# A change to a kernel

A Trainium2 kernel in raw Bass. Each change is traced through the code before it is run; then its result is given, and at the end why.

## The inputs

From the reference program:

~~~python
kernel_name = 'mk_prb_d4_jaxref_r8_2ae51d'
~~~

The reference program's inputs, by name, type and shape:

~~~text
L0_attn_x: float32 [16, 256, 128]
L0_attn_log_A: float32 [128, 64]
L0_attn_B_param: float32 [128, 64]
L0_attn_C_param: float32 [128, 64]
L0_attn_D_param: float32 [128]
L0_attn_log_dt: float32 [128]
L0_attn_ln_gamma: float32 [128]
L0_attn_ln_beta: float32 [128]
L0_attn_W_out: float32 [128, 128]
L0_attn_b_out: float32 [128]
L0_ffn_ln_scale: float32 [128]
L0_ffn_ln_bias: float32 [128]
L0_ffn_gate_w: float32 [8, 128]
L0_ffn_Wg: float32 [8, 128, 256]
L0_ffn_Wu: float32 [8, 128, 256]
L0_ffn_Wd: float32 [8, 256, 128]
L0_ffn_sWg: float32 [128, 256]
L0_ffn_sWu: float32 [128, 256]
L0_ffn_sWd: float32 [256, 128]
L1_attn_Wq: float32 [128, 128]
L1_attn_Wk: float32 [128, 128]
L1_attn_Wv: float32 [128, 128]
L1_attn_Wo: float32 [128, 128]
L1_attn_bo: float32 [128]
L1_ffn_w_gate: int32 [384, 128]
L1_ffn_w_up: int32 [384, 128]
L1_ffn_w_down: int32 [128, 384]
L2_attn_Wq: float32 [128, 128]
L2_attn_bq: float32 [128]
L2_attn_Wk: float32 [128, 128]
L2_attn_bk: float32 [128]
L2_attn_Wv: float32 [128, 128]
L2_attn_bv: float32 [128]
L2_attn_Wo: float32 [128, 128]
L2_attn_bo: float32 [128]
L2_ffn_w1_w: float32 [512, 128]
L2_ffn_w1_s: float32 [512]
L2_ffn_w2_w: float32 [512, 128]
L2_ffn_w2_s: float32 [512]
L2_ffn_h1_w: float32 [512, 512]
L2_ffn_h1_s: float32 [512]
L2_ffn_h2_w: float32 [512, 512]
L2_ffn_h2_s: float32 [512]
L2_ffn_w3_w: float32 [128, 512]
L2_ffn_w3_s: float32 [128]
L3_attn_Wq: float32 [128, 128]
L3_attn_Wk: float32 [128, 128]
L3_attn_Wv: float32 [128, 128]
L3_attn_Wo: float32 [128, 128]
L3_ffn_cn_w1: float32 [128, 128]
L3_ffn_cn_b1: float32 [128]
L3_ffn_cn_w2: float32 [128, 64]
L3_ffn_cn_b2: float32 [64]
L3_ffn_cn_w3: float32 [64, 32]
L3_ffn_cn_b3: float32 [32]
L3_ffn_cn_w4: float32 [32, 1]
L3_ffn_cn_b4: float32 [1]
L3_ffn_gc_w1: float32 [128, 64]
L3_ffn_gc_b1: float32 [64]
L3_ffn_gc_w2: float32 [64, 32]
L3_ffn_gc_b2: float32 [32]
L3_ffn_gc_w3: float32 [32, 1]
L3_ffn_gc_b3: float32 [1]
L3_ffn_adaptive_range: float32 [1]
~~~

## The kernel

This version passes the check below. Parts that the changes do not touch are left out, as marked.

~~~python
from contextlib import ExitStack
import concourse.bass as bass
from concourse import mybir
F32 = mybir.dt.float32
F16 = mybir.dt.float16
I32 = mybir.dt.int32
ALU = mybir.AluOpType
ACT = mybir.ActivationFunctionType
AX = mybir.AxisListType
P = 128
BATCH, SEQ, DM = 16, 256, 128
TILES = BATCH * SEQ // P
CHUNK = 512
NCH = BATCH * SEQ // CHUNK
TPC = CHUNK // P
NST = 64
NE = 8
INTER = 256
IT = INTER // P
HEADS, HD = 16, 8
NG = 4
EPS = 1e-5
ZEROS = 1024
MASKED = -60000.0
def sl(i, n):
    return bass.ds(i, n)
# ... lines 27 to 33 left out
    def sem(self, name):
        s = self.stage_sems.enter_context(self.nc.semaphore(name))
        self.used.append(s)
        return s
# ... lines 38 to 46 left out
    def sb(self, name, shape, dt=F32, ctx=None):
        return (ctx or self.ctx).enter_context(self.nc.sbuf_tensor(name, shape, dt))
# ... lines 49 to 51 left out
    z_ready, turned = k.sem(f"{tag}_z"), k.sem(f"{tag}_turned")
# ... lines 53 to 92 left out
XQ = 4
QT = TILES // XQ
PAIRS, N_EX = (NE + 1) * IT, NE + 1
CH = 8
STEPS = DM // CH
KD = 16
U32 = mybir.dt.uint32
TOKENS = BATCH * SEQ
ROW, SENT = DM + 16, DM + 2
BLOCKS = (2 * TOKENS + NE * (P - 1)) // P
# ... lines 103 to 112 stand in the diff
    w_hi = {n: sb(f"w_hi_{n}", [P, (NE + 1) * INTER], F16) for n in "gu"}
    w_lo = {n: sb(f"w_lo_{n}", [P, (NE + 1) * INTER], F16) for n in "gu"}
# ... lines 115 to 121 stand in the diff
    lags_i, lags = sb("lags_i", [P, 2, KD], I32), sb("lags", [P, 2, KD])
# ... lines 123 to 129 stand in the diff
    powers = powers_then_rows[:].rearrange("p (h c b) -> p h c b", h=2, b=KD)
    xg = powers_then_rows[:, 0:XR * TPC * SENT].rearrange("p (m b w) -> p m b w", m=XR, w=SENT)
# ... lines 132 to 135 left out
    v2, std2, s2 = sb("second_var", [P, TILES]), sb("second_std", [P, TILES]), sb("second_rstd", [P, TILES])
    gs, bias = sb("gate_scaled", [P, NE]), sb("gate_bias", [P, P])
    pr, first, second, tmp = (sb(f"gate_{n}", [P, TILES, NE]) for n in ("p", "first", "second", "tmp"))
    red, inv, top = sb("gate_red", [P, TILES]), sb("gate_inv", [P, TILES]), sb("gate_top", [P, 2, TILES])
    chosen = sb("gate_chosen", [P, TILES * NE], F16)
# ... lines 141 to 152 stand in the diff
    passed = scratch[0:1, 0:BLOCKS * NE].rearrange("p (b e) -> p b e", e=NE)
    sg, h = sb("ex_sg", [P, 2, CHUNK]), sb("ex_h_sb", [P, 3, IT, CHUNK])
    BLANK = BLOCKS * ROW // 4
    no_row = h[:].rearrange("p a b c -> p (a b c)")[:, 0:BLANK]
    ids, row_weight = sb("rows_back_to", [P, YR, TPC], U32), sb("rows_weight", [P, YR, TPC])
    xqh, xql = (xh[:, m * 2 * CHUNK:(m + 1) * 2 * CHUNK].rearrange("p (m t) -> p m t", m=2) for m in range(2))
    ysc = xl[:].bitcast(F32).rearrange("p (m b c) -> p m b c", m=YR, c=DM)
    st, mv, std, rstd = k.st, k.mv, k.std, k.rstd
# ... lines 161 to 163 left out
    ssm_in, gate_in, ln_in = k.sem("ssm_weights_in"), k.sem("gate_weights_in"), k.sem("ln_weights_in")
    gu_in = [k.sem(f"gate_up_in{m}") for m in range(2)]
    wds_in, wd_in, wout_in, rate_in, row_in = k.sem("shared_down_in"), k.sem("down_in"), k.sem("w_out_in"), k.sem("ssm_rate_in"), k.sem("ssm_row_in")
    const, ident_made, ids_set = k.sem("constants"), k.sem("ident_made"), k.sem("token_ids")
    stats_done, aggr_done, std_done = k.sem("n0_stats"), k.sem("n0_aggr"), k.sem("n0_std")
    rstd_done, z_ready, turned, xT_ready = k.sem("n0_rstd"), k.sem("n0_z"), k.sem("n0_turned"), k.sem("n0_xT")
    v2_done, std2_done, s2_done = k.sem("second_v"), k.sem("second_s"), k.sem("second_r")
# ... lines 171 to 173 left out
    k_stored, zero_set, rows_set = k.sem("ssm_stored"), k.sem("ssm_zeroed"), k.sem("stacked_rows_set")
# ... lines 175 to 177 left out
    slots_ready, map_ready = k.sem("slots_ready"), k.sem("map_ready")
    rows_blank, id_moved = k.sem("rows_blank"), k.sem("id_moved")
# ... lines 180 to 187 stand in the diff
    down_mm, acc_done = k.sem("ex_down"), k.sem("ex_acc")
    xg_in, q_turned = [k.sem(f"rows_in{m}") for m in range(XR)], k.sem("rows_turned")
# ... lines 190 to 196 stand in the diff
    lg = k.ps[:, LOGITS, 0:TILES * NE].rearrange("p (t e) -> p t e", e=NE)
    lg_parts = k.ps[:, LOGITS, 0:TILES * NE].rearrange("p (g c t e) -> p g c t e", g=2, c=4, e=NE)
    pick_rows = k.ident[:].rearrange("p (c f) -> p c f", f=32)[:, :, 0:NE]
# ... lines 200 to 204 left out
    def zt(t):
        return z[:, t, 0:DM]
# ... lines 207 to 214 stand in the diff
            xs = d["L0_attn_x"].rearrange("b (h p) d -> p (b h) d", p=P)
            def column(dst, src, sem):
                sp.dma_start(dst[:], src.rearrange("(p a) -> p a", a=1)).then_inc(sem, 16)
            def everywhere(dst, src, sem):
                sp.dma_start(dst[:], bass.AP(tensor=src.tensor, offset=src.offset, ap=[[0, P], [1, DM]])).then_inc(sem, 16)
            def load_x(q):
                sp.dma_start(k.x[:, q * QT:q * QT + QT, :], xs[:, q * QT:q * QT + QT, :]).then_inc(x_in[q], 16)
# ... lines 222 to 232 left out
            for n in "gu":
                sp.dma_start(wg[n][:, PARTS[0]], d["L0_ffn_sW" + n]).then_inc(gu_in[0], 16)
# ... lines 235 to 242 stand in the diff
                             d["L0_ffn_W" + n].rearrange("e p i -> p e i")).then_inc(gu_in[1], 16)
            for e in range(NE):
                sp.dma_start(wd[:, e * IT * DM:(e + 1) * IT * DM].rearrange("p (t d) -> p t d", t=IT),
                             d["L0_ffn_Wd"][e].rearrange("(t p) d -> p t d", p=P)).then_inc(wd_in, 16)
            sp.dma_start(w_out[:], d["W_outT"]).then_inc(wout_in, 16)
            sp.wait_ge(ids_set, 3)
            sp.dma_start(rows_in.rearrange("(p n) w -> p (n w)", p=P).rearrange("p (m w) -> p m w", m=4),
                         no_row.unsqueeze(1).to_broadcast([P, 4, BLANK])).then_inc(rows_blank, 16)
            sp.wait_ge(zero_set, 1)
            sp.dma_start(k.kpad[:, SEQ:KPAD], zero[:]).then_inc(k_stored, 16)
            sp.wait_ge(k_copied, 2)
            for j in range(4):
# ... lines 255 to 268 stand in the diff
                    sp.dma_start(yv[s, j], ysb[32 * j:32 * j + BATCH, s % 2]).then_inc(y_stored[s % 2], 16)
            def load_rows(q):
                if q >= XR:
                    sp.wait_ge(q_turned, q - XR + 1)
                    sp.wait_ge(ids_done, q - XR + 1)
# ... lines 274 to 284 stand in the diff
                if c >= 2:
                    sp.wait_ge(o_mm, c - 1)
                sp.dma_start(yc[:, c % 2].rearrange("d (b t) -> d b t", b=2),
                             k.yT[:, 2 * c:2 * c + 2, :]).then_inc(yc_in[c % 2], 16)
            load_y(0)
            for m in range(2):
# ... lines 291 to 328 stand in the diff
            pool.memset(k.ident16[:], 0.0).then_inc(const, 1)
            pool.memset(k.eps[:], EPS).then_inc(const, 1)
            pool.iota(lags_i[:, 0, :], pattern=[[-KD, KD]], base=SEQ - KD, channel_multiplier=0)
            pool.iota(lags_i[:, 1, :], pattern=[[-1, KD]], base=KD - 1, channel_multiplier=0).then_inc(const, 1)
            pool.iota(order_i[:], pattern=[[-1, NE]], base=NE, channel_multiplier=0).then_inc(const, 1)
            pool.wait_ge(const, 5)
            for m in (k.ident, k.ident16):
                pool.affine_select(out=m[:], in_=m[:], compare_op=ALU.not_equal, fill=1.0, base=0,
                                   pattern=[[-1, P]], channel_multiplier=1).then_inc(ident_made, 1)
# ... lines 338 to 340 left out
            pool.iota(marks_i[:, TILES:TILES + BLOCKS], pattern=[[1, BLOCKS]], base=0,
                      channel_multiplier=0).then_inc(ids_set, 1)
# ... lines 343 to 346 left out
            pool.tensor_copy(z[:, :, DM], marks_i[:, TILES + BLOCKS:]).then_inc(ids_set, 1)
            pool.memset(zero[:], 0.0).then_inc(zero_set, 1)
            pool.memset(z[:, :, SENT:], 0.0).then_inc(ids_set, 1)
            pool.memset(k.zero16[:], 0.0)
            pool.memset(ones16[:], 1.0).then_inc(const, 1)
            pool.memset(before[:], 1.0).then_inc(const, 1)
# ... lines 353 to 359 stand in the diff
                               base=0, pattern=[[0, 4], [-1, P]], channel_multiplier=1)
            pool.wait_ge(ids_set, 7)
            pool.wait_ge(z_ready, TILES)
            pool.wait_ge(rows_blank, 16)
            for n in range(2):
                pool.wait_ge(slots_ready, n + 1)
# ... lines 366 to 386 left out
        def _(act):
# ... lines 388 to 418 left out
            for c in range(NCH):
                at = slice(c * CHUNK, (c + 1) * CHUNK)
# ... lines 421 to 426 stand in the diff
                    act.wait_ge(h_ready, n - 1)
                act.activation(sg[:, n % 2, 0:cols], k.ps[:, GB[n % 2], 0:cols], ACT.Silu).then_inc(sg_ready, 1)
            act.wait_ge(k_mm, 1)
            for half in range(2):
                act.activation(kn[:, half, :], k.ps[:, KB[half], 0:SEQ], ACT.Copy).then_inc(k_copied, 1)
            def copy_y(s):
# ... lines 433 to 438 left out
                bank = k.ps[:, CB[m], :]
                back = bass.AP(tensor=bank.tensor, offset=bank.offset + SEQ - 1,
                               ap=[list(bank.ap[0]), [SEQ, 2], [-1, SEQ]])
                act.activation(ysb[:, m], back, ACT.Copy).then_inc(y_copied, 1)
            high_parts(1)
# ... lines 444 to 449 stand in the diff
                copy_y(s)
            def rows_high(q):
                cols = blocks(q) * P
                act.wait_ge(q_turned, q + 1)
                act.wait_ge(up_mm, (NCH + max(q - 1, 0)) * IT)
                act.activation(xqh[:, q % 2, 0:cols], k.ps[:, ROWS_B, 0:cols], ACT.Copy).then_inc(q_hi, 1)
            def copy_out(q):
# ... lines 457 to 459 left out
                for b in range(blocks(q)):
                    ins = act.activation(ysc[:, q % YR, b, :], k.ps[:, OB[q % 2], b * P:b * P + P], ACT.Copy,
                                         scale=row_weight[:, q % YR, b:b + 1])
                ins.then_inc(out_copied, 1)
            rows_high(0)
            for q in range(QUADS):
# ... lines 466 to 475 stand in the diff
                pe.wait_ge(step, 2)
                for half in range(2):
                    at = slice(64 * half, 64 * half + 64)
                    for n, a in enumerate((nr, cb)):
                        ins = pe.matmul(rates[at, n, :], a[at, :], k.ident[at, at], start=True, stop=True)
# ... lines 481 to 509 left out
            def kernel_sums():
# ... lines 511 to 520 left out
                for half in range(2):
                    for j in range(4):
                        o = k.ps[32 * j:32 * j + KD, KB[half], 0:SEQ].rearrange("p (c b) -> p c b", b=KD)[:, :, KD - 1]
                        row = (half * 4 + j) * KD
                        ins = pe.matmul(o, at_zero[:], d_row[:, row:row + KD], start=False, stop=True,
# ... lines 526 to 532 stand in the diff
                pe.matmul(totals, ones16[:, 0:P], chosen[:], start=True, stop=True, skip_group_check=True).then_inc(rank_mm, 1)
            def product(bank, n, it, c):
                at = slice(c * CHUNK, (c + 1) * CHUNK)
                own = slice(NE * INTER + it * P, NE * INTER + it * P + P)
                hi, lo = (part[n][:, own] for part in (w_hi, w_lo))
# ... lines 538 to 551 left out
            def down(g, own=None):
                if g >= NCH + 2:
                    pe.wait_ge(out_copied, g - NCH - 1)
                elif g >= 2:
                    pe.wait_ge(acc_done, g - 1)
                elif g == 1:
                    pe.wait_ge(slots_ready, 2)
# ... lines 559 to 589 stand in the diff
                ins.then_inc(o_mm, 1)
            turn_logits()
            kernel_sums()
            ranks()
            pe.wait_ge(w_lo_done, 2)
# ... lines 595 to 614 left out
            def quad(q, own, it):
                n = (NCH + q) * IT + it
                for name, bank, free, made in (("g", GB[n % 2], sg_ready, gate_mm), ("u", UB[n % 2], h_ready, up_mm)):
# ... lines 618 to 661 stand in the diff
            dve.memset(k.ps[:], 0.0)
            def statistics(q):
                dve.wait_ge(x_in[q], 16)
                for t in range(q * QT, q * QT + QT):
                    dve.bn_stats(st[:, t, :], k.x[:, t, :]).then_inc(stats_done, 1)
                dve.wait_ge(stats_done, q * QT + QT)
# ... lines 668 to 754 left out
            def slots():
# ... lines 756 to 772 left out
                for n, own in enumerate((first, second)):
                    link(dve.tensor_tensor(tmp[:], own[:], pos, ALU.mult))
                    link(dve.tensor_reduce(slot_f[:], tmp[:], AX.X, ALU.add))
                    dve.tensor_copy(slot[:, n, :], slot_f[:]).then_inc(slots_ready, 1)
                    dve.wait_ge(slots_ready, n + 1)
            def map_blocks():
# ... lines 779 to 794 stand in the diff
                    dve.wait_ge(rows_blank, 16)
                if g >= 3 and it == 0:
# ... lines 797 to 799 left out
                dve.tensor_tensor(h[:, g % 3, it, 0:cols], sg[:, n % 2, 0:cols], k.ps[:, UB[n % 2], 0:cols],
                                  ALU.mult).then_inc(h_ready, 1)
            def residual(c):
                at = slice(c * TPC, c * TPC + TPC)
# ... lines 804 to 811 stand in the diff
                dve.tensor_tensor(xc, xc, k.ps[:, OB[c % 2], :].rearrange("p (t c) -> p t c", c=P),
                                  ALU.add).then_inc(acc_done, 1)
            def add_out(c):
                dve.wait_ge(o_mm, c + 1)
                dve.wait_ge(x_plus, 2 * c + 2)
                xc = k.x[:, c * TPC:c * TPC + TPC, :]
                dve.tensor_tensor(xc, xc, k.ps[:, CB[1], :].rearrange("p (t c) -> p t c", c=P),
                                  ALU.add).then_inc(o_added, 1)
            def rows_low(q):
                cols = blocks(q) * P
                dve.wait_ge(q_hi, q + 1)
                if q >= YR:
                    dve.wait_ge(out_sent[q % YR], q // YR * TPC * 16)
                dve.tensor_tensor(xql[:, q % 2, 0:cols], k.ps[:, ROWS_B, 0:cols], xqh[:, q % 2, 0:cols],
# ... lines 826 to 838 stand in the diff
            def low_part(c):
                at = slice(c * CHUNK, (c + 1) * CHUNK)
# ... lines 841 to 846 left out
            pick(first, pr, top[:, 0, :])
            pick_second()
            gate_weights()
# ... lines 850 to 862 stand in the diff
                    map_blocks()
# ... lines 864 to 882 stand in the diff
    def __init__(self, k, tag, ctx):
        self.tag = tag
        self.qs, self.ks = k.stacked[tag]
# ... lines 886 to 888 left out
        self.hi = k.sb(f"{tag}_hi_sb", [P, HB, 2, CHUNK], F16, ctx=ctx)
        self.lo = k.sb(f"{tag}_lo_sb", [P, HB, 2, CHUNK], F16, ctx=ctx)
# ... lines 891 to 900 left out
def front(k, at, z_out, wq, wk, wv, aggregated):
    nc, tag = k.nc, at.tag
    aggr_done, std_done, rstd_done = k.sem(f"{tag}_aggr"), k.sem(f"{tag}_std"), k.sem(f"{tag}_rstd")
    z_ready, turned, xT_ready = k.sem(f"{tag}_z"), k.sem(f"{tag}_turned"), k.sem(f"{tag}_xT")
# ... lines 905 to 908 left out
    hi, lo, stored = at.hi, at.lo, at.stored
    with nc.Block() as block:
# ... lines 911 to 994 left out
        def _(sp):
# ... lines 996 to 999 left out
            def store(c):
                sp.wait_ge(lo_done, c * 2 + 2)
                for dst, n, high, low in ((at.qs, 0, slice(0, 2), 2), (at.ks, 1, slice(0, 3, 2), 1)):
# ... lines 1003 to 1005 left out
                    sp.dma_start(to[:, low, :], lo[:, c % HB, n, :]).then_inc(stored[c % HB], 16)
            for c in range(NCH):
                store(c)
                if c == 2:
                    sp.wait_ge(stored[0], 64)
# ... lines 1011 to 1017 stand in the diff
    s_in, v_set, blk_set = at.s_in, at.v_set, at.blk_set
# ... lines 1019 to 1024 left out
    t_in = [k.sem(f"{tag}_tin{m}") for m in range(2)]
# ... lines 1026 to 1029 left out
    with ExitStack() as st, nc.Block() as block:
# ... lines 1031 to 1052 left out
        def _(sp):
# ... lines 1054 to 1060 left out
            def load_k(batch):
                b, m = b_of(batch), batch[1]
                sp.wait_ge(t_mm, b * 12 + 1)
                src = at.of_batch(at.ks, b)
                sp.dma_start(kst[m][:], src).then_inc(t_in[m], 16)
            def load_q(batch):
                b, m = b_of(batch), batch[1]
                src = at.of_batch(at.qs, b)
# ... lines 1069 to 1071 left out
            def step(new, mid, old, done):
                if new is not None and not (isinstance(new[0], int) and new[0] == 0):
                    load_scores(new)
                if mid is not None:
                    b = b_of(mid)
                    load_k(mid)
                    sp.wait_ge(m_copied, b + 1)
                    sp.dma_start(at.qs[0:P:HD, 3, sl(b, 1), :].rearrange("c b t -> c (b t)"),
# ... lines 1080 to 1085 stand in the diff
                pool.tensor_tensor(k.x[:], k.x[:], bo[:].unsqueeze(1).to_broadcast([P, TILES, DM]),
                                   ALU.add).then_inc(bias_added, 1)
# ... lines 1088 to 1093 left out
            def keep_past(batch, g):
                b = b_of(batch)
                for n, blk in ((0, p0[:, g, :, 0:P]), (2, p1[:, g, :, :])):
                    pool.wait_ge(p_ready, 2 + b * 12 + g * 3 + n + 1)
                    pool.sem_inc(mask_turn, 1)
                    pool.affine_select(out=blk, in_=blk, compare_op=ALU.is_ge, fill=0.0, base=0,
                                       pattern=[[0, 4], [1, P]], channel_multiplier=-1).then_inc(p_masked, 1)
# ... lines 1101 to 1137 left out
            def values(batch, g):
                h, m = batch
                pe.wait_ge(p_ready, 2 + b_of(batch) * 12 + g * 3 + 3)
                pe.wait_ge(p_masked, b_of(batch) * 8 + g * 2 + 2)
                pe.wait_ge(cx_ready, b_of(batch) * NG + g + 2)
                for j in range(4):
                    o = k.ps[32 * j:32 * j + 32, PV_B, 0:SEQ]
                    pe.matmul(o, va[m][:, 0, 4 * g + j, :], p0[:, g, j, :], start=True, stop=False)
                    ins = pe.matmul(o[:, P:SEQ], va[m][:, 1, 4 * g + j, :], p1[:, g, j, :], start=False, stop=True)
                ins.then_inc(pv_mm, 1)
# ... lines 1148 to 1296 left out
    gate_mm, up_mm, sg_ready, h_ready = k.sem("f1_gate"), k.sem("f1_up"), k.sem("f1_silu"), k.sem("f1_h")
    down_mm, added, stats_done = k.sem("f1_down"), k.sem("f1_add"), k.sem("f1_stats")
# ... lines 1299 to 1384 left out
    prep, scaled = k.sem("l2_prep"), k.sem("l2_w3_and_bias")
# ... lines 1386 to 1388 left out
    a_mm, sg_ready, h_ready = k.sem("f2_a"), k.sem("f2_sg"), k.sem("f2_h")
    hi1_done, lo1_done = k.sem("f2_h1_hi"), k.sem("f2_h1_lo")
    b_mm, g1_done, hi2_done, lo2_done = k.sem("f2_b"), k.sem("f2_g1"), k.sem("f2_h2_hi"), k.sem("f2_h2_lo")
    c_mm, g2_done, d_mm, x_added = k.sem("f2_c"), k.sem("f2_g2"), k.sem("f2_d"), k.sem("f2_x")
    OUT_B, W_B = 4, (5, 6, 7)
    scale = 1.0 / float(HD) ** 0.5
# ... lines 1395 to 1497 left out
                    def silu(t):
                        act.wait_ge(a_mm, i * 8 + 2 * t + 1)
                        act.wait_ge(h_ready, i * 4 + t + 1)
                        act.activation(sg[:, t % 2, :], k.ps[:, t % 2, :], ACT.Silu,
                                       scale=w["s1"][:, t:t + 1]).then_inc(sg_ready, 1)
# ... lines 1503 to 1553 left out
                        dve.scalar_tensor_tensor(out=h1[:, t, :], in0=k.ps[:, 2 + t % 2, :], scalar=w["s2"][:, t:t + 1],
                                                 in1=sg[:, t % 2, :], op0=ALU.mult, op1=ALU.mult).then_inc(h_ready, 1)
# ... lines 1556 to 1626 left out
    for part, name in ((k.w_hi, "hi"), (k.w_lo, "lo")):
# ... lines 1628 to 1676 left out
GT = GC * TPC
def coupling(k, beta, z):
    nc, w = k.nc, k.w
    G = range(GROUPS)
# ... lines 1681 to 1685 left out
    out_ready, x_plus = [k.sem(f"c_out{g}") for g in G], [k.sem(f"c_xplus{g}") for g in G]
    x_final, stored = k.sem("c_x_final"), k.sem("out_stored")
    HT = GT // 2
# ... lines 1689 to 1832 left out
    k.beta, k.nbeta = k.sb("beta_b", [P, BATCH], ctx=c), k.sb("minus_beta", [P, BATCH], ctx=c)
    k.nalpha = k.sb("minus_alpha", [P, 1], ctx=c)
def layer3(k):
    w, beta = k.w, k.beta
# ... lines 1837 to 1845 left out
UPTO = 99
def layer1_weights(k, c, weight, everywhere):
# ... lines 1848 to 1853 left out
    weight(c, "f1_down", [P, KT1, DM], d["f1_downT"].rearrange("(t p) c -> p t c", p=P), I32)
def layer1(k, l2):
    w = k.w
    with ExitStack() as a:
# ... lines 1858 to 1864 stand in the diff
    with ExitStack() as ctx:
        k = Program(nc, ctx, dram, out)
        k.ps = ctx.enter_context(nc.psum_tensor("banks", [P, 8, 512], F32))
        k.x = k.sb("x_res", [P, TILES, DM])
        k.xT = k.sb("xnT", [P, BATCH * SEQ])
# ... lines 1870 to 1876 stand in the diff
        k.yT = nc.dram_tensor("conv_out", (DM, BATCH, SEQ), F32).ap()
        k.stacked = {tag: tuple(nc.dram_tensor(f"{tag}_{n}_stacked", (P, ROWS, BATCH, SEQ), F16).ap() for n in "qk")
                     for tag in ("at1", "at3")}
        k.w, k.loads, k.w_hi, k.w_lo = {}, [], {}, {}
        def weight(c, name, shape, src, dt=F32):
            k.w[name] = k.sb("w_" + name, shape, dt, ctx=c)
            k.loads.append((k.w[name][:], src))
        def column(c, name, src):
            weight(c, name, [P, 1], src.rearrange("(p a) -> p a", a=1))
        def everywhere(c, name, src):
            weight(c, name, [P, DM], bass.AP(tensor=src.tensor, offset=src.offset, ap=[[0, P], [1, DM]]))
        k.late = {}
        for layer, declare in ((1, lambda: layer1_weights(k, ctx, weight, everywhere)),
# ... lines 1890 to 1892 left out
            k.late[layer] = (ctx.enter_context(nc.semaphore(f"weights{layer}_arrived")), k.loads)
# ... lines 1894 to 1949 left out
~~~

## The check

Each version is built for the chip and then run in the instruction-level simulator with its race detector on. The run must end, and the outputs must be finite and agree with the reference within bounds. A version can fail by a data race, a semaphore race, a deadlock, NaN or inf, wrong values, a read of memory that it has not written, or a refusal by the build. The simulator fills memory that was never written with NaN and refuses most reads of bytes that still belong to an earlier tile.

## Change 1, to the kernel above

~~~diff
--- before.py
+++ after.py
@@ -103,10 +103,15 @@
 QUADS = -(-BLOCKS // TPC)
 NO_ROW = 2.0 * TOKENS
 XR, YR = 3, 4
-AHEAD = 6
+AHEAD = 3
+def set_stacked_rows(sp, k, tag, keys, done):
+    zeros = k.zero16[:, 0:SEQ].unsqueeze(1).to_broadcast([P, BATCH, SEQ])
+    sp.dma_start(k.stacked[tag][keys][:, 3], zeros).then_inc(done, 16)
+def set_stacked_ones(sp, k, tag, done):
+    ones = k.ones16[0:HEADS].unsqueeze(1).to_broadcast([HEADS, BATCH, SEQ])
+    sp.dma_start(k.stacked[tag][1][0:P:HD, 3], ones).then_inc(done, 16)
 def layer0(k, ctx):
     nc, d = k.nc, k.dram
-    k.late0 = [late for layer, late in k.late.items() if 0 < layer < UPTO]
     sb = lambda name, shape, dt=F32: k.sb(name, shape, dt, ctx=ctx)
     shared = sb("gate_up_then_toeplitz", [P, 2 * (NE + 1) * INTER])
     wg = {n: shared[:, m * (NE + 1) * INTER:(m + 1) * (NE + 1) * INTER] for m, n in enumerate("gu")}
@@ -115,7 +120,8 @@
     wd = sb("w_Wd", [P, (NE + 1) * IT * DM])
     w_out, gate = sb("w_W_out", [P, DM]), sb("w_gate", [P, NE])
     ffn_scale, ffn_bias, log_dt = (sb(f"w_{n}", [P, 1]) for n in ("ffn_scale", "ffn_bias", "log_dt"))
-    gamma, beta, b_out = (sb(f"w_{n}", [P, DM]) for n in ("gamma", "beta", "b_out"))
+    gamma, beta, b_out = sb("w_gamma", [P, 1]), sb("w_beta", [P, 1]), sb("w_b_out", [P, DM])
+    w_beta = sb("w_W_out_beta", [P, DM])
     log_A, B, C = (sb(f"w_{n}", [P, NST]) for n in ("log_A", "B", "C"))
     z = sb("xn_tok", [P, TILES, ROW])
     xh, xl = sb("ex_x_hi", [P, BATCH * SEQ], F16), sb("ex_x_lo", [P, BATCH * SEQ], F16)
@@ -123,7 +129,8 @@
     order_i, order = sb("order_i", [P, NE], I32), sb("order", [P, NE])
     marks_i, marks = sb("marks_i", [P, 2 * TILES + BLOCKS], I32), sb("marks", [P, TILES + BLOCKS])
     filled_levels, block_of = marks[:, 0:TILES], marks[:, TILES:TILES + BLOCKS]
-    before, ones16 = sb("tokens_ahead", [P, P], F16), sb("ones16", [P, SEQ], F16)
+    before, ones16 = sb("tokens_ahead", [P, P], F16), k.ones16
+    ones, anti = sb("ones", [P, P]), sb("anti_triangle", [P, P])
     dt, ea, nr, cb = sb("ssm_dt", [P, 1]), sb("ssm_ea", [P, NST]), sb("ssm_nr", [P, NST]), sb("ssm_cb", [P, NST])
     rate_T = sb("ssm_rate_T", [P, 2, P // 2])
     powers_then_rows = sb("ssm_powers", [P, 2 * (P // 2) * KD])
@@ -141,12 +148,14 @@
     weight = sb("gate_weight", [P, 2, TILES])
     slot_f, slot = sb("slot_f", [P, TILES]), sb("slot", [P, 2, TILES], U32)
     ends = sb("expert_ends", [P, 2, 4 + NE])
-    map_f, expert_map = sb("expert_map_f", [1, BLOCKS]), sb("expert_map", [1, BLOCKS], I32)
-    toe = shared[:, 0:2 * CH * SEQ].rearrange("p (m c t) -> p m c t", m=2, c=CH)
+    map_f, expert_map = sb("expert_map_f", [1, BLOCKS]), sb("expert_map", [1, BLOCKS, IT], I32)
+    toe = [a.rearrange("p (c t) -> p c t", c=CH) for a in (powers_then_rows[:], shared[:, 0:CH * SEQ],
+                                                          shared[:, CH * SEQ:2 * CH * SEQ])]
     yg = shared[:, 0:YR * 2 * CHUNK].rearrange("p (m k t c) -> p m k t c", m=YR, k=2, c=DM)
     ysb = sb("conv_ysb", [P, 2, 2, SEQ])
     yc = sb("conv_chunk", [P, 2, CHUNK])
     so_far = ysb[:].rearrange("p a b c -> p (a b c)")[:, 0:2 * 48 * NE].rearrange("p (m t e) -> p m t e", m=2, e=NE)
+    kernel_rows, sums, y_bias = (a[:].rearrange("p t e -> p (t e)") for a in (pr, tmp, second))
     scratch = yc[:].rearrange("p a b -> p (a b)")
     levels = scratch[:, 0:NE * TILES].rearrange("p (e j) -> p e j", e=NE)
     pos = scratch[:, NE * TILES:2 * NE * TILES].rearrange("p (t e) -> p t e", e=NE)
@@ -180,8 +189,10 @@
     rows_sent = [k.ctx.enter_context(nc.semaphore(f"rows_sent{m}")) for m in range(2)]
     x_plus, w_hi_done, w_lo_done = k.sem("x_plus"), k.sem("w_hi"), k.sem("w_lo")
     hi_done, lo_done = k.sem("ex_xh"), k.sem("ex_xl")
-    scaled, u_ready = k.sem("conv_scaled"), k.sem("conv_u")
-    t_in = [k.sem(f"conv_toeplitz{m}") for m in range(2)]
+    u_ready, x_copied = k.sem("conv_u"), k.sem("x_copied")
+    t_in = [k.sem(f"conv_toeplitz{m}") for m in range(3)]
+    rows_back, folded = k.sem("kernel_rows_back"), k.sem("W_out_folded")
+    sums_mm, sums_copied, bias_mm, bias_ready = k.sem("kernel_sums"), k.sem("kernel_sums_copied"), k.sem("beta_out"), k.sem("beta_out_ready")
     c_mm, y_copied, y_stored = k.sem("conv_mm"), k.sem("conv_y"), [k.sem(f"conv_stored{m}") for m in range(2)]
     yc_in, o_mm, o_added = [k.sem(f"out_in{m}") for m in range(2)], k.sem("out_mm"), k.sem("out_added")
     gate_mm, up_mm, sg_ready, h_ready = k.sem("ex_gate"), k.sem("ex_up"), k.sem("ex_silu"), k.sem("ex_h")
@@ -190,7 +201,7 @@
     q_hi, q_lo, ids_done = k.sem("rows_hi_done"), k.sem("rows_lo_done"), k.sem("rows_ids")
     out_copied = k.sem("expert_out_copied")
     out_sent = [k.ctx.enter_context(nc.semaphore(f"expert_out_sent{m}")) for m in range(YR)]
-    yg_in, sum_mm, combined = [k.sem(f"outs_in{m}") for m in range(YR)], k.sem("outs_summed"), k.sem("combined")
+    yg_in, sum_mm = [k.sem(f"outs_in{m}") for m in range(YR)], k.sem("outs_summed")
     GB, UB, OB, CB = (0, 1), (2, 3), (4, 5), (6, 7)
     LOGITS, RANKS, RATES, KB, RAW, ROWS_B = 4, 5, 3, (7, 6), (6, 7), 6
     PARTS = (slice(NE * INTER, N_EX * INTER), slice(0, NE * INTER))
@@ -207,8 +218,14 @@
     def blocks(q):
         return min(TPC, BLOCKS - q * TPC)
     def out_chunk(q):
-        c = q - 2
+        c = q - 3
         return c if 0 <= c < NCH else None
+    def toe_slot(s):
+        return s % 3 if s < STEPS - 1 else 1
+    def toe_loads(s):
+        return sum(toe_slot(n) == toe_slot(s) for n in range(s + 1))
+    def toe_before(s):
+        return max((n for n in range(s) if toe_slot(n) == toe_slot(s)), default=None)
     with nc.Block() as block:
         @block.sync
         def _(sp):
@@ -235,8 +252,8 @@
             sp.dma_start(wd[:, NE * IT * DM:].rearrange("p (t d) -> p t d", t=IT),
                          d["L0_ffn_sWd"].rearrange("(t p) d -> p t d", p=P)).then_inc(wds_in, 16)
             sp.dma_start(d_row[:], d["D_row"].rearrange("(a p) -> a p", a=1)).then_inc(row_in, 16)
-            everywhere(gamma, d["L0_attn_ln_gamma"], ln_in)
-            everywhere(beta, d["L0_attn_ln_beta"], ln_in)
+            column(gamma, d["L0_attn_ln_gamma"], ln_in)
+            column(beta, d["L0_attn_ln_beta"], ln_in)
             everywhere(b_out, d["L0_attn_b_out"], ln_in)
             for n in "gu":
                 sp.dma_start(wg[n][:, PARTS[1]].rearrange("p (e i) -> p e i", i=INTER),
@@ -255,14 +272,11 @@
                 dst = bass.AP(tensor=k.kpad.tensor, offset=j * KPAD, ap=[[KD, KD], [4 * KPAD, 2 * KD], [1, KD]])
                 sp.dma_start(dst, kn[32 * j:32 * j + KD].rearrange("p h (c b) -> p (h c) b", b=KD)).then_inc(k_stored, 16)
             sp.wait_ge(k_stored, 80)
-            sp.wait_ge(w_lo_done, 4)
             def toeplitz(s):
-                if s >= STEPS:
-                    return
-                if s >= 2:
-                    sp.wait_ge(c_mm, s - 1)
+                if toe_before(s) is not None:
+                    sp.wait_ge(c_mm, toe_before(s) + 1)
                 src = bass.AP(tensor=k.kpad.tensor, offset=s * CH * KPAD, ap=[[1, P], [KPAD, CH], [1, SEQ]])
-                sp.dma_start(toe[:, s % 2], src).then_inc(t_in[s % 2], 16)
+                sp.dma_start(toe[toe_slot(s)], src).then_inc(t_in[toe_slot(s)], 16)
             def store_y(s):
                 sp.wait_ge(y_copied, s + 1)
                 for j in range(4):
@@ -274,11 +288,18 @@
                 src = rows_in[q * CHUNK:q * CHUNK + blocks(q) * P, 0:SENT].rearrange("(b p) w -> p b w", p=P)
                 sp.dma_start(xg[:, q % XR, 0:blocks(q), :], src).then_inc(xg_in[q % XR], 16)
             toeplitz(0)
+            sp.wait_ge(w_lo_done, 4)
             toeplitz(1)
+            toeplitz(2)
+            sp.wait_ge(slots_ready, 2)
+            sp.dma_start(kernel_rows, k.kpad[:, 0:SEQ]).then_inc(rows_back, 16)
             for s in range(STEPS):
-                toeplitz(s + 2)
+                if s + 3 < STEPS - 1:
+                    toeplitz(s + 3)
+                if s == STEPS - 3:
+                    toeplitz(STEPS - 1)
                 store_y(s)
-            sp.wait_ge(map_ready, 1)
+            sp.wait_ge(map_ready, IT)
             for m in range(2):
                 sp.wait_ge(y_stored[m], STEPS // 2 * 64)
             def load_y(c):
@@ -291,38 +312,31 @@
                 sp.wait_ge(rows_sent[m], TILES * 16)
             for q in range(XR):
                 load_rows(q)
-            late = [(arrived, dst, from_dram) for arrived, weights in k.late0 for dst, from_dram in weights]
-            each_time = -(-len(late) // (QUADS - XR))
+            arrived, late = k.late[1]
             for q in range(QUADS):
                 c = out_chunk(q + 1)
                 if c:
                     load_y(c)
                 if q + XR < QUADS:
                     load_rows(q + XR)
-                for arrived, dst, from_dram in late[q * each_time:(q + 1) * each_time]:
+                for dst, from_dram in late[q:q + 1]:
                     sp.dma_start(dst, from_dram).then_inc(arrived, 16)
-                if q == 11:
-                    sp.wait_ge(zero_set, 2)
-                    zeros = k.zero16[:, 0:SEQ].unsqueeze(1).to_broadcast([P, BATCH, SEQ])
-                    ones = ones16[0:HEADS].unsqueeze(1).to_broadcast([HEADS, BATCH, SEQ])
-                    for stacks in k.stacked.values():
-                        for dst in stacks:
-                            sp.dma_start(dst[:, 3], zeros).then_inc(rows_set, 16)
-                    sp.wait_ge(rows_set, 64)
-                    for _, ks in k.stacked.values():
-                        sp.dma_start(ks[0:P:HD, 3], ones).then_inc(rows_set, 16)
+                if q in (9, 11):
+                    set_stacked_rows(sp, k, "at1", q == 11, rows_set)
+                if q == 14:
+                    sp.wait_ge(rows_set, 32)
+                    set_stacked_ones(sp, k, "at1", rows_set)
             for m in range(YR):
                 sp.wait_ge(out_sent[m], sum(blocks(q) for q in range(m, QUADS, YR)) * 16)
             for c in range(NCH):
                 if c >= YR:
-                    sp.wait_ge(combined, c - YR + 1)
+                    sp.wait_ge(sum_mm, c - YR + 1)
                 for n in range(2):
                     at = n * TOKENS + c * CHUNK
                     sp.dma_start(yg[:, c % YR, n], rows_out[at:at + CHUNK, :].rearrange("(t p) c -> p t c", p=P)
                                  ).then_inc(yg_in[c % YR], 16)
-            sp.wait_ge(rows_set, 96)
-            for arrived, weights in k.late0:
-                sp.wait_ge(arrived, 16 * len(weights))
+            sp.wait_ge(rows_set, 48)
+            sp.wait_ge(arrived, 16 * len(late))
         @block.gpsimd
         def _(pool):
             pool.memset(k.ident[:], 0.0).then_inc(const, 1)
@@ -353,7 +367,11 @@
             pool.memset(at_zero[:, 0:KD - 1], 0.0)
             pool.memset(at_zero[:, KD - 1:KD], 1.0).then_inc(zero_set, 1)
             pool.memset(k.mask_qk[:], 0.0).then_inc(const, 1)
-            pool.wait_ge(const, 10)
+            pool.memset(ones[:], 1.0)
+            pool.memset(anti[:], 1.0).then_inc(const, 1)
+            pool.wait_ge(const, 11)
+            pool.affine_select(out=anti[:], in_=anti[:], compare_op=ALU.is_ge, fill=0.0, base=1 - P,
+                               pattern=[[1, P]], channel_multiplier=1).then_inc(ident_made, 1)
             pool.affine_select(out=before[:], in_=before[:], compare_op=ALU.is_ge, fill=0.0, base=-1,
                                pattern=[[1, P]], channel_multiplier=-1).then_inc(ident_made, 1)
             pool.affine_select(out=k.mask_qk[:], in_=k.mask_qk[:], compare_op=ALU.is_ge, fill=MASKED,
@@ -421,6 +439,12 @@
                 act.activation(xh[:, at], k.xT[:, at], ACT.Copy).then_inc(hi_done, 1)
             act.wait_ge(chain, 4)
             act.activation(pr[:], pr[:], ACT.Exp).then_inc(exped, 1)
+            def second_norm(tiles):
+                for t in tiles:
+                    act.activation(u[t % 2][:, t // 2, :], zt(t), ACT.Copy, scale=s2[:, t:t + 1]).then_inc(u_ready, 1)
+            act.wait_ge(s2_done, 1)
+            act.wait_ge(z_ready, TILES)
+            second_norm(range(TILES // 2))
             def silu(n, cols=CHUNK):
                 act.wait_ge(gate_mm, n + 1)
                 if n >= 2:
@@ -444,6 +468,8 @@
             for c in range(NCH):
                 for it in range(IT):
                     silu(c * IT + it)
+                if c == 0:
+                    second_norm(range(TILES // 2, TILES))
                 if c >= 3:
                     copy_y(c - 3)
             for s in range(NCH - 3, STEPS):
@@ -466,10 +492,14 @@
                 silu((NCH + q) * IT, blocks(q) * P)
                 if q + 1 < QUADS:
                     rows_high(q + 1)
-                silu((NCH + q) * IT + 1, blocks(q) * P)
                 if q:
                     copy_out(q - 1)
+                silu((NCH + q) * IT + 1, blocks(q) * P)
             copy_out(QUADS - 1)
+            for c in range(NCH):
+                act.wait_ge(sum_mm, c + 1)
+                act.activation(k.x[:, c * TPC:c * TPC + TPC, :], k.ps[:, c, :].rearrange("p (t c) -> p t c", c=P),
+                               ACT.Copy).then_inc(x_copied, 1)
         @block.tensor
         def _(pe):
             def rate_turns():
@@ -526,7 +556,7 @@
                                         skip_group_check=True)
                 ins.then_inc(k_mm, 1)
             def ranks():
-                pe.wait_ge(ident_made, 3)
+                pe.wait_ge(ident_made, 4)
                 pe.wait_ge(chosen_set, 1)
                 pe.wait_ge(xT_ready, NCH)
                 pe.matmul(ahead, before[:], chosen[:], start=True, stop=True, skip_group_check=True)
@@ -559,31 +589,45 @@
                 pe.wait_ge(h_ready, (g + 1) * IT)
                 for t in range(TPC if own is None else len(own)):
                     for it in range(IT):
-                        at = (NE * INTER if own is None else own[t]) + it * DM
+                        at = NE * INTER + it * DM if own is None else own[t][it]
                         ins = pe.matmul(k.ps[:, OB[g % 2], t * P:t * P + P], h[:, g % 3, it, t * P:t * P + P],
                                         wd[:, sl(at, DM)], start=(it == 0), stop=(it == IT - 1), skip_group_check=True)
                 ins.then_inc(down_mm, 1)
             def convolve(s):
                 m, bank = s % 2, CB[s % 2]
                 if s == 0:
-                    pe.wait_ge(u_ready, 2 * XQ)
+                    pe.wait_ge(u_ready, TILES)
                     pe.wait_ge(k_copied, 2)
-                pe.wait_ge(t_in[m], s // 2 * 16 + 16)
+                pe.wait_ge(t_in[toe_slot(s)], toe_loads(s) * 16)
+                block_of = toe[toe_slot(s)]
                 if s >= 2:
                     pe.wait_ge(y_copied, s - 1)
                 for c in range(CH):
                     g, j = c // 4, c % 4
                     o = k.ps[32 * j:32 * j + BATCH, bank, g * SEQ:g * SEQ + SEQ]
-                    pe.matmul(o, u[0][:, :, s * CH + c], toe[:, m, c, :], start=True, stop=False, skip_group_check=True)
-                    ins = pe.matmul(o[:, 0:P], u[1][:, :, s * CH + c], toe[:, m, c, P:SEQ], start=False, stop=True,
+                    pe.matmul(o, u[0][:, :, s * CH + c], block_of[:, c, :], start=True, stop=False, skip_group_check=True)
+                    ins = pe.matmul(o[:, 0:P], u[1][:, :, s * CH + c], block_of[:, c, P:SEQ], start=False, stop=True,
                                     skip_group_check=True)
                 ins.then_inc(c_mm, 1)
+            def beta_sums():
+                pe.wait_ge(folded, 2)
+                pe.wait_ge(rows_back, 16)
+                pe.wait_ge(y_copied, STEPS)
+                for n in range(2):
+                    ins = pe.matmul(k.ps[:, CB[1], n * DM:n * DM + DM], kernel_rows[:, n * P:n * P + P], w_beta[:],
+                                    start=True, stop=True)
+                ins.then_inc(sums_mm, 1)
+            def beta_out():
+                pe.wait_ge(sums_copied, 1)
+                pe.matmul(k.ps[:, CB[1], 0:DM], anti[:], sums[:, DM:2 * DM], start=True, stop=True)
+                pe.matmul(k.ps[:, CB[1], DM:2 * DM], anti[:], sums[:, 0:DM], start=True, stop=False)
+                pe.matmul(k.ps[:, CB[1], DM:2 * DM], ones[:], sums[:, DM:2 * DM], start=False, stop=True).then_inc(bias_mm, 1)
             def project_out(c):
                 pe.wait_ge(yc_in[c % 2], c // 2 * 16 + 16)
                 if c:
                     pe.wait_ge(o_added, c)
                 else:
-                    pe.wait_ge(y_copied, STEPS)
+                    pe.wait_ge(bias_ready, 1)
                 for t in range(TPC):
                     ins = pe.matmul(k.ps[:, CB[1], t * P:t * P + P], yc[:, c % 2, t * P:t * P + P], w_out[:],
                                     start=True, stop=True)
@@ -618,44 +662,54 @@
                     pe.wait_ge(free, n - 1)
                     for b, e in enumerate(own):
                         o, x_hi, x_lo = k.ps[:, bank, b * P:b * P + P], xqh[:, q % 2, b * P:b * P + P], xql[:, q % 2, b * P:b * P + P]
-                        hi, lo = (part[name][:, sl(e + it * P, P)] for part in (w_hi, w_lo))
+                        hi, lo = (part[name][:, sl(e[it], P)] for part in (w_hi, w_lo))
                         pe.matmul(o, hi, x_hi, start=True, stop=False, skip_group_check=True)
                         pe.matmul(o, hi, x_lo, start=False, stop=False, skip_group_check=True)
                         ins = pe.matmul(o, lo, x_hi, start=False, stop=True, skip_group_check=True)
                     ins.then_inc(made, 1)
-            pe.wait_ge(map_ready, 1)
+            pe.wait_ge(map_ready, IT)
             pe.wait_ge(w_lo_done, 4)
             pe.wait_ge(wd_in, 16 * NE)
             last = None
             for q in range(QUADS):
                 if q % AHEAD == 0:
-                    _, first_columns = nc.values_load_multi_w_load_instructions(
-                        expert_map[0:1, q * TPC:min((q + AHEAD) * TPC, BLOCKS)], engines=(mybir.EngineType.PE,),
-                        min_val=0, max_val=NE * INTER,
-                        skip_runtime_bounds_check_because="a count of at most NE ends, times INTER")
-                own = first_columns[q % AHEAD * TPC:q % AHEAD * TPC + blocks(q)]
+                    _, columns = nc.values_load_multi_w_load_instructions(
+                        expert_map[0:1].rearrange("p b i -> p (b i)")[:, q * TPC * IT:min((q + AHEAD) * TPC, BLOCKS) * IT],
+                        engines=(mybir.EngineType.PE,), min_val=0, max_val=NE * INTER + P,
+                        skip_runtime_bounds_check_because="a count of at most NE ends, times INTER, and a half")
+                own = [columns[(q % AHEAD * TPC + b) * IT:(q % AHEAD * TPC + b + 1) * IT] for b in range(blocks(q))]
                 if q == 0:
                     turn_rows(0)
                 pe.wait_ge(q_lo, q + 1)
                 quad(q, own, 0)
                 if q + 1 < QUADS:
                     turn_rows(q + 1)
-                quad(q, own, 1)
                 if q:
                     down(NCH + q - 1, last)
+                quad(q, own, 1)
+                if q == 1:
+                    beta_sums()
+                if q == 2:
+                    beta_out()
                 if out_chunk(q) is not None:
-                    if out_chunk(q) == 0:
-                        pe.wait_ge(wout_in, 16)
                     project_out(out_chunk(q))
                 last = own
             down(NCH + QUADS - 1, last)
+            def x_so_far(c):
+                pe.matmul(k.ps[:, c, :], k.ident[:], k.x[:, c * TPC:c * TPC + TPC, :].rearrange("p t c -> p (t c)"),
+                          start=True, stop=False, skip_group_check=True)
+            pe.wait_ge(o_added, NCH)
+            pe.wait_ge(h_ready, (NCH + QUADS) * IT)
+            for c in (0, 1, 2, 3, 6, 7):
+                x_so_far(c)
+            pe.wait_ge(out_copied, QUADS)
+            for c in OB:
+                x_so_far(c)
             for c in range(NCH):
                 pe.wait_ge(yg_in[c % YR], c // YR * 32 + 32)
-                if c >= YR:
-                    pe.wait_ge(combined, c - YR + 1)
                 for n in range(2):
-                    ins = pe.matmul(k.ps[:, c % YR, :], k.ident[:], yg[:, c % YR, n].rearrange("p t c -> p (t c)"),
-                                    start=(n == 0), stop=(n == 1))
+                    ins = pe.matmul(k.ps[:, c, :], k.ident[:], yg[:, c % YR, n].rearrange("p t c -> p (t c)"),
+                                    start=False, stop=(n == 1), skip_group_check=True)
                 ins.then_inc(sum_mm, 1)
         @block.vector
         def _(dve):
@@ -779,16 +833,15 @@
                 link(dve.tensor_tensor(passed, block_of[0:1].unsqueeze(2).to_broadcast([1, BLOCKS, NE]),
                                        ends[0:1, 1, 4:].unsqueeze(1).to_broadcast([1, BLOCKS, NE]), ALU.is_ge))
                 link(dve.tensor_reduce(map_f[:], passed, AX.X, ALU.add))
-                dve.tensor_scalar(expert_map[:], map_f[:], float(INTER), None, ALU.mult).then_inc(map_ready, 1)
-            def second_norm(q):
-                for t in range(q * QT, q * QT + QT):
-                    dve.scalar_tensor_tensor(out=u[t % 2][:, t // 2, :], in0=zt(t), scalar=s2[:, t:t + 1], in1=gamma[:],
-                                             op0=ALU.mult, op1=ALU.mult).then_inc(scaled, 1)
-                dve.wait_ge(scaled, q * QT + QT)
-                at = slice(q * QT // 2, q * QT // 2 + QT // 2)
-                for half in range(2):
-                    dve.tensor_tensor(u[half][:, at, :], u[half][:, at, :],
-                                      beta[:].unsqueeze(1).to_broadcast([P, QT // 2, DM]), ALU.add).then_inc(u_ready, 1)
+                for it in range(IT):
+                    dve.tensor_scalar(expert_map[:, :, it], map_f[:], float(INTER), float(it * P), ALU.mult,
+                                      ALU.add).then_inc(map_ready, 1)
+            def fold():
+                dve.wait_ge(wout_in, 16)
+                dve.wait_ge(ln_in, 48)
+                dve.tensor_scalar(w_beta[:], w_out[:], beta[:, 0:1], None, ALU.mult).then_inc(folded, 1)
+                dve.wait_ge(folded, 1)
+                dve.tensor_scalar(w_out[:], w_out[:], gamma[:, 0:1], None, ALU.mult).then_inc(folded, 1)
             def gated(g, it, cols=CHUNK):
                 n = g * IT + it
                 if g == 0 and it == 0:
@@ -804,8 +857,8 @@
                 dve.wait_ge(acc_done, c + 1)
                 dve.tensor_tensor(k.x[:, at, :], k.x[:, at, :], z[:, at, 0:DM], ALU.add).then_inc(x_plus, 1)
                 dve.wait_ge(x_plus, 2 * c + 1)
-                dve.tensor_tensor(k.x[:, at, :], k.x[:, at, :], b_out[:].unsqueeze(1).to_broadcast([P, TPC, DM]),
-                                  ALU.add).then_inc(x_plus, 1)
+                both = k.x[:, at, :].rearrange("p (b h) d -> p b (h d)", h=2)
+                dve.tensor_tensor(both, both, y_bias.unsqueeze(1).to_broadcast([P, 2, 2 * DM]), ALU.add).then_inc(x_plus, 1)
             def add(c):
                 dve.wait_ge(down_mm, c + 1)
                 xc = k.x[:, c * TPC:c * TPC + TPC, :]
@@ -826,13 +879,19 @@
                                   ALU.subtract).then_inc(q_lo, 1)
                 dve.tensor_copy(row_weight[:, q % YR, 0:blocks(q)], xg[:, q % XR, 0:blocks(q), DM + 1])
                 dve.tensor_copy(ids[:, q % YR, 0:blocks(q)], xg[:, q % XR, 0:blocks(q), DM]).then_inc(ids_done, 1)
-            def combine(c):
-                xc = k.x[:, c * TPC:c * TPC + TPC, :]
+            def copy_sums():
+                dve.wait_ge(sums_mm, 1)
+                dve.tensor_copy(sums, k.ps[:, CB[1], 0:2 * DM]).then_inc(sums_copied, 1)
+            def bias_rows():
+                dve.wait_ge(bias_mm, 1)
+                dve.tensor_tensor(y_bias.rearrange("p (h d) -> p h d", h=2),
+                                  k.ps[:, CB[1], 0:2 * DM].rearrange("p (h d) -> p h d", h=2),
+                                  b_out[:].unsqueeze(1).to_broadcast([P, 2, DM]), ALU.add).then_inc(bias_ready, 1)
+                dve.wait_ge(bias_ready, 1)
+            def final_statistics(c):
                 dve.wait_ge(sum_mm, c + 1)
-                dve.tensor_tensor(xc, xc, k.ps[:, c % YR, :].rearrange("p (t c) -> p t c", c=P), ALU.add).then_inc(combined, 1)
-                dve.wait_ge(combined, c + 1)
                 for t in range(c * TPC, c * TPC + TPC):
-                    dve.bn_stats(st[:, t, :], k.x[:, t, :]).then_inc(stats_done, 1)
+                    dve.bn_stats(st[:, t, :], k.ps[:, c, t % TPC * P:t % TPC * P + P]).then_inc(stats_done, 1)
                 dve.wait_ge(stats_done, TILES + c * TPC + TPC)
                 for t in range(c * TPC, c * TPC + TPC):
                     dve.bn_aggr(mv[:, t, :], st[:, t, :])
@@ -850,13 +909,9 @@
             slots()
             low_part(1)
             low_parts(1)
-            dve.wait_ge(ln_in, 48)
-            second_norm(0)
             for c in range(NCH):
                 for it in range(IT):
                     gated(c, it)
-                if c + 1 < XQ:
-                    second_norm(c + 1)
                 if c + 2 < NCH:
                     low_part(c + 2)
                 if c == NCH - 2:
@@ -864,19 +919,22 @@
                 if c:
                     add(c - 1)
             add(NCH - 1)
-            for c in range(NCH):
-                residual(c)
+            fold()
             rows_low(0)
             for q in range(QUADS):
                 gated(NCH + q, 0, blocks(q) * P)
                 if q + 1 < QUADS:
                     rows_low(q + 1)
                 gated(NCH + q, 1, blocks(q) * P)
+                if q == 1:
+                    copy_sums()
+                if q == 2:
+                    bias_rows()
                 if out_chunk(q) is not None:
+                    residual(out_chunk(q))
                     add_out(out_chunk(q))
-            dve.wait_ge(o_added, NCH)
             for c in range(NCH):
-                combine(c)
+                final_statistics(c)
 ROWS = 4
 HB = 3
 class Heads:
@@ -1011,7 +1069,7 @@
                     for m in range(2):
                         at.load_scores(sp, m, m)
     k.free_retired()
-def attend(k, at, wo, bo):
+def attend(k, at, wo, bo, later=None):
     nc, tag = k.nc, at.tag
     scale = 1.0 / float(HD) ** 0.5
     BLK = [(0, 0), (1, 0), (1, 1)]
@@ -1080,6 +1138,8 @@
                                  mT[:]).then_inc(m_stored, 16)
                     load_q(mid)
             steps(sp, step)
+            if later is not None:
+                later(sp)
         @block.gpsimd
         def _(pool):
             if bo is not None:
@@ -1858,7 +1918,19 @@
         k.v = k.sb("v_all1", [P, TILES, DM], ctx=a)
         at = Heads(k, "at1", a)
         front(k, at, None, w["a1q"], w["a1k"], w["a1v"], True)
-        attend(k, at, w["a1o"], w["a1bo"])
+        rows_set = k.sem("stacked_rows_set3")
+        def later(sp):
+            for arrived, weights in (k.late[layer] for layer in (2, 3)):
+                for dst, from_dram in weights:
+                    sp.dma_start(dst, from_dram).then_inc(arrived, 16)
+            for keys in range(2):
+                set_stacked_rows(sp, k, "at3", keys, rows_set)
+            sp.wait_ge(rows_set, 32)
+            set_stacked_ones(sp, k, "at3", rows_set)
+            sp.wait_ge(rows_set, 48)
+            for arrived, weights in (k.late[layer] for layer in (2, 3)):
+                sp.wait_ge(arrived, 16 * len(weights))
+        attend(k, at, w["a1o"], w["a1bo"], later)
     layer2_parts(k, l2)
     ffn1(k)
 def build(nc, dram, out):
@@ -1870,7 +1942,7 @@
         k.ident, k.ident16 = k.sb("ident", [P, P]), k.sb("ident16", [P, P], F16)
         k.mask_qk = k.sb("mask_qk", [P, 4, P], F16)
         k.eps = k.sb("eps", [P, 1])
-        k.zero16 = k.sb("zero16", [P, ZEROS], F16)
+        k.zero16, k.ones16 = k.sb("zero16", [P, ZEROS], F16), k.sb("ones16", [P, SEQ], F16)
         k.st, k.mv = k.sb("ln_stats", [P, TILES, 6]), k.sb("ln_mv", [P, TILES, 2])
         k.std, k.rstd, k.z8 = k.sb("ln_std", [P, TILES]), k.sb("ln_rstd", [P, TILES]), k.sb("ln_z", [P, 8, DM])
         k.kpad = nc.dram_tensor("kernel_padded", (DM, KPAD), F32).ap()
~~~

### Trace

1. The hunks in order.
 - AHEAD goes from 6 to 3, two helpers for the stacked rows appear, and `late0` goes.
 - gamma and beta become [P,1], and `w_beta`, `ones` and `anti` are new. `ones16` moves to `k`.
 - `expert_map` becomes [1,71,2]. `toe` becomes three slots. Views are laid over pr, tmp and second.
 - Semaphores are added or dropped, and `out_chunk` is q-3.
 - SP: toeplitz schedule, kernel row reload, late loads, waits.
 - Pool: anti-triangle. ACT: second_norm, copy_out order, final copy of x.
 - PE: beta products, register columns, x sums in PSUM. DVE: fold, bias, statistics from PSUM.
 - attend gains `later`, which carries layers 2 and 3 and the at3 rows.

2. Toeplitz slots. Each holds 8*256 = 2048 floats; powers has 2*64*16 = 2048, and shared has 4608, of which 4096 are used. Slot 0 takes s=0,3,..,12, slot 1 takes 1,4,..,13 and 15, slot 2 takes 2,5,..,14. Trip s=0 loads 3 after c_mm>=1; s=11 loads 14 after c_mm>=12; s=13 loads 15 after c_mm>=14. `toe_loads(15)` is 6, so PE waits for 96. Each reload follows the product that waited for the previous load, so no two loads of one slot share an unfinished count.

3. Does toeplitz(0) overwrite powers too early? It follows `k_stored, 80`, which follows k_copied 2 and so k_mm. Slots 1 and 2 follow `w_lo_done, 4`. `xg` (3*4*130 = 1560 floats) is loaded after store_y(15), which means y_copied 16. Closed.

4. `kernel_rows` lies over pr. Its DMA follows `slots_ready, 2`, after the gate's use on DVE, and its source follows k_stored 80. PE waits for rows_back 16. tmp receives sums at q=1, and second receives y_bias at q=2, both later on DVE than slots(). SP's new wait on slots_ready cannot form a cycle with convolve, since ranks comes earlier on PE.

5. Algebra of beta. The lag iotas give kpad column j = K[255-j]. Product n puts lag 255-(128n+p) on partition p. `anti` is one where p+j-127>=0, so `anti` with S1 sums lags up to p for tokens 0 to 127. The second half takes anti with S0 and ones with S1. The `start=True` on columns DM:2*DM clears the bank's bits but not the finished first half, by the Trainium skill's PSUM page, and the ones product then accumulates. gamma scales rows d of W_outT, the channel partition of `yc`. Tile t is b*2+h, and `both` is split that way. The values match.

6. Order of the beta steps. PE waits for folded 2, rows_back and y_copied 16 before bank 7. DVE copies at q=1, PE overwrites after sums_copied, and bias_rows follows bias_mm. project_out(0), at q=3, waits for bias_ready. The removed `wout_in` wait is covered by fold(), which waits for it before folded. residual(c) reads y_bias after DVE waited for bias_ready; add_out waits for x_plus 2c+2.

7. New constants. `ones` has no increment, but `anti` follows with const, the pool waits for 11, and anti's select is ident_made 3, before's is 4. PE waits for 4. The removed `zero_set, 2` wait: SP waits for rows_sent, whose DMAs the pool issues after const 11, and zero16's memset is ahead of those increments. The same chain serves ones16.

8. expert_map. `map_ready` rises twice; SP and PE wait for 2. Each load of three quads takes 24 values, the last (q=15) 142-120 = 22. The maximum column is 2176, and 2176+128 = 2304 equals both widths. At q=3 the old `last` keeps 8 values beside the new 24, where before it kept 4; temporaries for `e + it * P` are gone. The register limit is not printed, so no failure follows.

9. Reordered quads. PE: quad 0, turn, down(q-1), quad 1. ACT: silu 0, rows_high, copy_out(q-1), silu 1. At q=5 down(12) needs h_ready 26, set by q=4, and out_copied 3, from copy_out(2). copy_out(4) then needs that down. No cycle. load_y(c) at q=c+2 waits for o_mm c-1, issued at PE q=c+1, whose rows were loaded by then.

10. ACT second_norm writes u after s2_done and z_ready TILES; 16+16 increments meet `u_ready, TILES`. Where u lies is in left out lines, so an alias cannot be judged.

11. The end. x_so_far starts banks 0-3 after h_ready 52, bank 6 after q_lo waits, bank 7 after o_added 8, banks 4 and 5 after out_copied 18. Each bank gets a full start, then two products with start=False add. The yg slot reuse waits for sum_mm. ACT overwrites k.x chunk c after sum_mm c+1, later than PE's read of that chunk.

12. Do two engines meet in a bank there? `act.wait_ge(sum_mm, c + 1)` then ACT reads bank c, and `dve.wait_ge(sum_mm, c + 1)` then bn_stats reads bank c. Nothing orders the two reads. The Trainium skill's PSUM page says read against read on one bank and quadrant also collides on the chip. The bytes are only read, so there is no value race. Whether the detector treats two reads as a conflict is not settled by the printed lines; this stays an open risk.

13. Late loads. `late[q:q + 1]` covers 18 weights over 18 quads; more would leave `16 * len(late)` unmet. The layer 1 list is partly left out, so its count is not known. rows_set ends at 32+16 = 48 as awaited. Layers 2 and 3 are loaded and awaited inside attend, ahead of layer2_parts and ffn1. `stacked_rows_set3` is created after front; the retirement lines are left out.

14. Space: layer 0 loses 1016 bytes and gains 1536+284, with ones16's 512 moved to longer life. That growth is small.

15. Weighing. The schedules, counts and algebra close. The riskiest new access is the paired ACT and DVE read of bank c, ordered after PE by `sum_mm` but not against each other; with no write in the pair, a data race over bytes does not arise. The forecast is a pass, with a bank conflict as the main alternative.

Verdict before the run: it passes the check (chance of passing: 66 in 100).

### Result

The version failed with a data race.

~~~text
PsumBankConflict: PSUM bank conflict (core 0): Activation READ(banks) and the earlier DVE READ(banks) both use PSUM bank 0, partitions 0-31, and nothing orders them: the earlier instruction is DVE instruction #319 and engine Activation is only synchronized with DVE instructions through #315.
Prior Instruction I-6257 : DVE BNStats out=[dt.float32@ln_stats_set+18:[[192, 128], [1, 6]]] in=[dt.float32@banks_set+384:[[4096, 128], [1, 128]]]  update:S[n0_stats]++1
Current Instruction I-1265 : ACT Activation wait:S[outs_summed]>=1 out=[dt.float32@x_res_set:[[4096, 128], [1, 512]]] in=[dt.float32@banks_set:[[4096, 128], [1, 512]], 0, 1, 0] func=ActivationFunctionType.Copy  update:S[x_copied]++1
~~~

## Trying a fix

Step 12 found this. Activation #I-1265, held only by outs_summed>=1, and DVE BNStats #I-6257 (instruction #319) both read bank 0; ACT knows DVE only through #315. The copy must follow the chunk's four n0_stats increments, so ACT needs that wait.

~~~diff
--- before.py
+++ after.py
@@ -499,4 +499,5 @@
             for c in range(NCH):
                 act.wait_ge(sum_mm, c + 1)
+                act.wait_ge(stats_done, TILES + c * TPC + TPC)
                 act.activation(k.x[:, c * TPC:c * TPC + TPC, :], k.ps[:, c, :].rearrange("p (t c) -> p t c", c=P),
                                ACT.Copy).then_inc(x_copied, 1)
~~~

The count is the one DVE itself awaits, 36 for chunk 0 and 64 for chunk 7, so all four reads of bank c precede the copy. Later increments follow DVE's own wait, so no semaphore race arises. DVE needs nothing from these copies, so no cycle forms. What remains is a fault hidden behind this one: the layer 1 weight count, the later loads or left-out aliases in attention. Chance of passing: 77 in 100.

The patched version passed the check.

The run confirms that ordering ACT's copy behind the chunk's four `bn_stats` removes the conflict, and that nothing behind it fails this check, the layer 1 weight count included; the patched version was not run on a chip. The patch cures the fault. The try's "must follow" is stricter than the rule: `bn_stats` could instead wait for the chunk's `x_copied`, since either order of the two reads will do. The patch gives up the overlap of the copy with DVE's statistics on the same bank, and keeps the rest of the change. No other printed place needs the same wait.

## Why change 1 failed

The deciding rule is in the Trainium skill's PSUM page: two different engines on one bank and 32-partition quadrant need an order, two reads included. The detector applies it too. Before the change, the removed `combine` had DVE alone read the summed banks and took `bn_stats` from `k.x`, so no second engine read them.

A chip is exposed too (not run): that page measured ScalarE read with VectorE read raising `PSUM_COLLISION`, with wrong data returned to the readers.

The trace in hindsight. Step 12 reached the exact pair and recalled the skill's read-against-read rule. It then left the matter as "an open risk" on the ground that the detector's treatment of two reads was unsettled. The printed check does not mention bank conflicts, so that doubt was fair; the message settles it. Step 15 went wrong in its weighing: "with no write in the pair, a data race over bytes does not arise" holds for the bytes, but it was used to forecast a pass, and the rule goes by bank and quadrant, with or without a write. Step 12's "so there is no value race" does not make the values safe on a chip either, since colliding readers there can get wrong data.

The recounted figures hold: `toe_loads(15)` = 6, the last register load of 22 values, `h_ready` 52, the 18 late trips. They did not bear on the failure. Step 13's unknown, the length of the layer 1 list, did no harm either: the patched version passed.

To carry over. When a change makes ScalarE and VectorE both read the same PSUM bank and quadrant, look for waits that order the two readers, in either direction; a shared wait on TensorE does not order them. Under the skill's bank and quadrant rule, two reads need an order as much as a read and a write do.
